# A change to a kernel

A Trainium2 kernel in raw Bass. Each change is traced through the code before it is run; then its result is given, and at the end why.

## The inputs

From the reference program:

~~~python
kernel_name = 'mk_conv_seq_d2_conv_nchw512_5059f5'
~~~

The reference program's inputs, by name, type and shape:

~~~text
x: float32 [8, 512, 128, 128]
L0_conv_w_down: float32 [256, 2, 3, 3]
L0_conv_w_conv: float32 [8, 2]
L0_conv_w_up: float32 [512]
L1_conv_bias: float32 [512]
L1_conv_up_filter: float32 [12]
L1_conv_down_filter: float32 [12]
~~~

## The kernel

This version passes the check below. Parts that the changes do not touch are left out, as marked.

~~~python
from contextlib import ExitStack
import numpy as np
import concourse.bass as bass
from concourse import mybir
ALU = mybir.AluOpType
ACT = mybir.ActivationFunctionType
AX = mybir.AxisListType
F32 = mybir.dt.float32
P = 128
B, CH, H, W = 8, 512, 128, 128
C = CH // 2
CB = C // P
HO, WO = H // 2, W // 2
PX = HO * WO
TAPS = 2 * 3 * 3
K, N = 8, 2
KM_ITERS, EM_ITERS = 10, 10
EPS = 1e-6
FT = 12
UH, UW = 2 * H, 2 * W
SLOPE, GAIN = 0.2, 2.0 ** 0.5
QR = 16
NQ = HO // QR
IN_ROWS = 2 * QR + 1
V_ROWS = 10
T_ROWS = QR - V_ROWS
GR = P // B
G_PX = PX // GR
UNITS = B * CH // 2
GROUPS = UNITS // 2
# ... lines 31 to 64 left out
def build(nc, x, w_down, w_conv, w_up, bias, up_filter, down_filter, consts, out):
    at = constants()[1]
    ctx = ExitStack()
    with ctx:
        def sb(name, shape, dt=F32):
            return ctx.enter_context(nc.sbuf_tensor(name, shape, dt))
        def sem(name):
            return ctx.enter_context(nc.semaphore(name))
        conv_dram = nc.dram_tensor("conv_dram", (B * C, PX), F32, kind="Internal").ap()
        mean_dram = nc.dram_tensor("mean_dram", (B, K, PX), F32, kind="Internal").ap()
        bank = [ctx.enter_context(nc.psum_tensor(f"bank{i}", [P, 512], F32)) for i in range(8)]
        n_small = at["up_taps"][0]
        cst = sb("cst", [P, n_small])
        up_t = sb("up_t", [P, UH])
        down_t = sb("down_t", [P, 2, H])
        up_f = sb("up_f", [P, FT])
        down_f = sb("down_f", [P, FT])
        ones = sb("ones", [P, P])
        w_up_all = sb("w_up_all", [P, CH])
        coef = sb("coef", [P, B * CH])
        bias_all = sb("bias_all", [P, B * CH])
        wc_all = sb("wc_all", [P, K, N])
        def const(name):
            a, b = at[name]
            return cst[:, a:b]
        ident = const("ident")
        number = const("number")
        small_loaded = sem("small_loaded")
        taps_loaded = sem("taps_loaded")
        ready = sem("ready")
        def convolution():
            with ExitStack() as own:
                def sb(name, shape, dt=F32):
                    return own.enter_context(nc.sbuf_tensor(name, shape, dt))
                def sem(name):
                    return own.enter_context(nc.semaphore(name))
# ... lines 101 to 112 left out
                UB = CB * NQ
                order = [(i, kh, kw) for i in range(2) for kh in (1, 0, 2) for kw in (1, 0, 2)]
                def conv_in(n, i, kh, kw, r0, r1):
                    c0 = (1, 0, 1)[kw]
                    return rows_in[n % 2][:, i, 2 * r0 + kh:2 * (r1 - 1) + kh + 1:2, c0:c0 + 2 * (63 if kw == 0 else 64) - 1:2]
                block = own.enter_context(nc.Block())
                @block.sync
                def _(sp):
                    sp.dma_start(cst[:], consts[:, 0:n_small]).then_inc(small_loaded, 16)
                    with nc.allow_non_contiguous_dma(reason="a few small weights"):
                        sp.dma_start(tap_w[:], w_down.rearrange("(b c) i h w -> c b (i h w)", b=CB)).then_inc(small_loaded, 16)
                    sp.dma_start(up_f[:], up_filter.rearrange("(o t) -> o t", o=1).to_broadcast([P, FT])).then_inc(small_loaded, 16)
                    sp.dma_start(down_f[:], down_filter.rearrange("(o t) -> o t", o=1).to_broadcast([P, FT])).then_inc(small_loaded, 16)
                    sp.dma_start(w_up_all[:], w_up.rearrange("(o t) -> o t", o=1).to_broadcast([P, CH])).then_inc(small_loaded, 16)
                    sp.dma_start(wc_all[:].rearrange("p k n -> p (k n)"), w_conv.rearrange("k n -> (k n)").rearrange("(o t) -> o t", o=1).to_broadcast([P, K * N])).then_inc(small_loaded, 16)
                    for b in range(B):
                        sp.dma_start(bias_all[:, b * CH:(b + 1) * CH], bias.rearrange("(o t) -> o t", o=1).to_broadcast([P, CH])).then_inc(small_loaded, 16)
                    sp.dma_start(taps[:], consts[:, n_small:n_small + 2 * FT * UH]).then_inc(taps_loaded, 16)
                    def load(b, n, wait):
                        cb, q = n // NQ, n % NQ
                        if wait is not None:
                            sp.wait_ge(v_done, wait)
                            sp.wait_ge(t_done, wait)
                        lo = 1 if q == 0 else 0
                        src = x[bass.ds(b, 1)] if not isinstance(b, int) else x[b:b + 1]
                        src = src.rearrange("o (b c i) h w -> (o b) c i h w", b=CB, i=2)[cb]
                        sp.dma_start(rows_in[n % 2][:, :, lo:, :],
                                     src[:, :, 2 * QR * q - 1 + lo:2 * QR * (q + 1), :]).then_inc(in_loaded[n % 2], 16)
                    for n in range(UB):
                        load(0, n, n - 1 if n >= 2 else None)
                    with sp.Fori(1, B) as b:
                        for n in range(UB):
                            load(b, n, UB * b + n - 1)
                @block.vector
                def _(v):
                    v.memset(ones[:], 1.0).then_inc(ready, 1)
                    v.wait_ge(small_loaded, 16 * (6 + B))
                    v.tensor_tensor(diag[:], ident[:, None, :].to_broadcast([P, CB * TAPS, P]),
                                    tap_w[:].rearrange("p b t -> p (b t)")[:, :, None].to_broadcast([P, CB * TAPS, P]),
                                    ALU.mult).then_inc(diag_ready, 1)
                    v.wait_ge(taps_loaded, 16)
                    v.tensor_scalar(up_f[:], up_f[:], 2.0, None, ALU.mult).then_inc(ready, 1)
                    v.wait_ge(ready, 2)
                    n = 2
                    for t in range(FT):
                        for mat, f, k in ((up_t[:], up_f, 0), (down_t[:].rearrange("p j o -> p (j o)"), down_f, 1)):
                            where = taps[:, (k * FT + t) * UH:(k * FT + t + 1) * UH]
                            if t == 0:
                                v.tensor_scalar(mat, where, f[:, t:t + 1], None, ALU.mult).then_inc(ready, 1)
                            else:
                                v.wait_ge(ready, n - 1)
                                v.scalar_tensor_tensor(out=mat, in0=where, scalar=f[:, t:t + 1], in1=mat,
                                                       op0=ALU.mult, op1=ALU.add).then_inc(ready, 1)
                            n += 1
                    def unit(b, n, first):
                        cb, q = n // NQ, n % NQ
                        v.wait_ge(in_loaded[n % 2], 16 * (n // 2 + 1) if first else (16 * (UB // 2)) * b + 16 * (n // 2 + 1))
                        if not (first and n < 2):
                            v.wait_ge(conv_stored[n % 2], 16 * (n // 2) if first else (16 * (UB // 2)) * b + 16 * (n // 2))
                        for s, (i, kh, kw) in enumerate(order):
                            r0 = 1 if (q == 0 and kh == 0) else 0
                            dst = conv[n % 2][:, r0:V_ROWS, (1 if kw == 0 else 0):]
                            w = tap_w[:, cb, (i * 3 + kh) * 3 + kw:(i * 3 + kh) * 3 + kw + 1]
                            src = conv_in(n, i, kh, kw, r0, V_ROWS)
                            last = s == TAPS - 1
                            if s == 0:
                                ins = v.tensor_scalar(dst, src, w, None, ALU.mult)
                            else:
                                v.wait_ge(vec_step, (TAPS - 1) * n + s if first else (TAPS - 1) * UB * b + ((TAPS - 1) * n + s))
                                ins = v.scalar_tensor_tensor(out=dst, in0=src, scalar=w, in1=dst, op0=ALU.mult, op1=ALU.add)
                            ins.then_inc(v_done if last else vec_step, 1)
                    for n in range(UB):
                        unit(0, n, True)
                    with v.Fori(1, B) as b:
                        for n in range(UB):
                            unit(b, n, False)
                @block.tensor
                def _(pe):
                    pe.wait_ge(diag_ready, 1)
                    def unit(b, n, first):
                        cb = n // NQ
                        pe.wait_ge(in_loaded[n % 2], 16 * (n // 2 + 1) if first else (16 * (UB // 2)) * b + 16 * (n // 2 + 1))
                        if not (first and n < 2):
                            pe.wait_ge(t_copied, n - 1 if first else UB * b + (n - 1))
                        acc = bank[n % 2][:, 0:T_ROWS * WO].rearrange("p (r w) -> p r w", r=T_ROWS)
                        for s, (i, kh, kw) in enumerate(order):
                            mm = pe.matmul(acc[:, :, (1 if kw == 0 else 0):],
                                           diag[:, cb * TAPS + (i * 3 + kh) * 3 + kw, :],
                                           conv_in(n, i, kh, kw, V_ROWS, QR), start=(s == 0), stop=(s == TAPS - 1),
                                           skip_group_check=True)
                        mm.then_inc(t_done, 1)
                    for n in range(UB):
                        unit(0, n, True)
                    with pe.Fori(1, B) as b:
                        for n in range(UB):
                            unit(b, n, False)
                @block.scalar
                def _(act):
                    def unit(b, n, first):
                        cb, q = n // NQ, n % NQ
                        act.wait_ge(t_done, n + 1 if first else UB * b + (n + 1))
                        if not (first and n < 2):
                            act.wait_ge(conv_stored[n % 2], 16 * (n // 2) if first else (16 * (UB // 2)) * b + 16 * (n // 2))
                        nc.scalar.activation(conv[n % 2][:, V_ROWS:, :].rearrange("p r w -> p (r w)"),
                                             bank[n % 2][:, 0:T_ROWS * WO], ACT.Copy).then_inc(t_copied, 1)
                        act.wait_ge(t_copied, n + 1 if first else UB * b + (n + 1))
                        act.wait_ge(v_done, n + 1 if first else UB * b + (n + 1))
                        rows = conv_dram[cb * P:(cb + 1) * P] if first else conv_dram[bass.ds(C * b + cb * P, P)]
                        act.dma_start(rows[:, q * QR * WO:(q + 1) * QR * WO],
                                      conv[n % 2][:].rearrange("p r w -> p (r w)")).then_inc(conv_stored[n % 2], 16)
                    for n in range(UB):
                        unit(0, n, True)
                    with act.Fori(1, B) as b:
                        for n in range(UB):
                            unit(b, n, False)
                    for i in range(2):
                        act.wait_ge(conv_stored[i], 16 * B * UB // 2)
        def clusters(soh, sohn):
            with ExitStack() as own:
                def sb(name, shape, dt=F32):
                    return own.enter_context(nc.sbuf_tensor(name, shape, dt))
                def sem(name):
                    return own.enter_context(nc.semaphore(name))
                NB = PX // P
# ... lines 237 to 287 left out
                ITERS = KM_ITERS + 1
                STEPS = 11
                block = own.enter_context(nc.Block())
                @block.sync
                def _(sp):
                    for cb in range(CB):
                        sp.dma_start(xx[:, cb, :], conv_dram[cb * P:(cb + 1) * P]).then_inc(xx_loaded, 16)
                @block.vector
                def _(v):
                    n = 0
                    def chain(ins):
                        nonlocal n
                        n += 1
                        ins.then_inc(step, 1)
                        v.wait_ge(step, n)
                    v.wait_ge(xx_loaded, 16 * CB)
# ... lines 304 to 310 left out
                    for cb in range(CB):
                        v.tensor_scalar(xs[:, cb, :], xx[:, cb, :], mn[:, cb:cb + 1], rng[:, cb:cb + 1],
                                        ALU.subtract, ALU.mult).then_inc(xs_ready, 1)
                    v.tensor_copy(wgt[:].rearrange("p b k -> p (b k)"), const("first_points")).then_inc(w_ready, 1)
                    for i in range(CB):
# ... lines 316 to 324 left out
                    with v.Fori(0, ITERS) as r:
                        m = 0
                        def chain_r(ins):
                            nonlocal m
                            m += 1
                            ins.then_inc(step, 1)
                            v.wait_ge(step, r * STEPS + (base + m))
                        v.wait_ge(xc_ready, r + 1)
# ... lines 333 to 373 left out
                    chain(v.tensor_tensor(same[:], same[:], const("before").rearrange("p (k j) -> p k j", k=K), ALU.mult))
# ... lines 375 to 386 left out
                def _(pe):
                    for t in range(NB * CB // 4):
                        cb, b0 = t % CB, 4 * (t // CB)
                        pe.wait_ge(xs_ready, cb + 1)
                        if t >= 4:
                            pe.wait_ge(tr_copied, t - 3)
                        for j in range(4):
                            mm = pe.transpose(bank[4 + t % 4][:, j * P:(j + 1) * P], xs[:, cb, (b0 + j) * P:(b0 + j + 1) * P], ident)
                        mm.then_inc(tr_ready, 1)
                    pe.wait_ge(tr_copied, NB * CB // 4)
                    for i in range(CB):
                        for t in range(NB):
                            mm = pe.matmul(bank[i][:, 0:C], xs_t[:, t, i * P:(i + 1) * P], xs_t[:, t, :],
                                           start=(t == 0), stop=(t == NB - 1))
                        mm.then_inc(gram_mm, 1)
                    pe.wait_ge(ready, 1)
                    with pe.Fori(0, ITERS) as r:
                        pe.wait_ge(w_ready, r + 2)
                        for i in range(CB):
                            for j in range(CB):
                                mm = pe.matmul(bank[2][:, i * K:(i + 1) * K], gram[:, j, i * P:(i + 1) * P], wgt[:, j, :],
                                               start=(j == 0), stop=(j == CB - 1))
                        mm.then_inc(xc_ready, 1)
                        pe.wait_ge(wx_ready, r + 1)
                        for j in range(CB):
                            mm = pe.matmul(bank[3][:, 0:K], ones[:], wx[:, j, :], start=(j == 0), stop=(j == CB - 1))
                        mm.then_inc(c2_ready, 1)
                        pe.wait_ge(oh_ready, r + 1)
                        for j in range(CB):
                            mm = pe.matmul(bank[4][:, 0:K], ones[:], oh[:, j, :], start=(j == 0), stop=(j == CB - 1))
                        mm.then_inc(cnt_ready, 1)
                    pe.wait_ge(w_ready, ITERS + 2)
                    for t in range(8):
                        if t >= 2:
                            pe.wait_ge(cl_copied, t - 1)
                        for j in range(CB):
                            mm = pe.matmul(bank[t % 2][0:K, :], ohn[:, j, :], xx[:, j, t * 512:(t + 1) * 512],
                                           start=(j == 0), stop=(j == CB - 1))
                        mm.then_inc(cl_mm, 1)
                    pe.wait_ge(sd_ready, 1)
                    pe.matmul(bank[5][:, 0:K], ones[0:K, :], spread_d[:], start=True, stop=True).then_inc(sp_bcast, 1)
                    pe.wait_ge(soh_ready, 1)
                    for j in range(CB):
                        mm = pe.matmul(bank[6][:, 0:K], ones[:], soh[:, j, :], start=(j == 0), stop=(j == CB - 1))
                    mm.then_inc(scnt_ready, 1)
                @block.scalar
                def _(act):
                    for t in range(NB * CB // 4):
                        cb, b0 = t % CB, 4 * (t // CB)
                        act.wait_ge(tr_ready, t + 1)
                        nc.scalar.activation(xs_t[:, b0:b0 + 4, cb * P:(cb + 1) * P],
                                             bank[4 + t % 4][:].rearrange("p (t c) -> p t c", t=4), ACT.Copy).then_inc(tr_copied, 1)
                    for t in range(8):
                        act.wait_ge(cl_mm, t + 1)
                        nc.scalar.activation(cl[:, t * 512:(t + 1) * 512], bank[t % 2][0:K, :], ACT.Copy).then_inc(cl_copied, 1)
                    act.wait_ge(cl_mean, 1)
                    nc.scalar.activation(xs[0:K, 0, :], cl[:], ACT.Square, bias=cl_neg[:, 0:1],
                                         accum_out=spread[:, 0:1]).then_inc(cl_spread, 1)
        def cluster_means(sohn):
            with ExitStack() as own:
                def sb(name, shape, dt=F32):
                    return own.enter_context(nc.sbuf_tensor(name, shape, dt))
                def sem(name):
                    return own.enter_context(nc.semaphore(name))
# ... lines 451 to 456 left out
                T = PX // 512
                block = own.enter_context(nc.Block())
                @block.sync
                def _(sp):
                    for b in range(B):
                        if b >= 2:
                            sp.wait_ge(cm_mm, T * (b - 1))
                        sp.dma_start(xb[b % 2][:], conv_dram[b * C:(b + 1) * C].rearrange("(j c) p -> c j p", j=CB)).then_inc(xb_loaded[b % 2], 16)
                @block.tensor
                def _(pe):
                    for b in range(B):
                        pe.wait_ge(xb_loaded[b % 2], 16 * (b // 2 + 1))
                        for t in range(T):
                            u = b * T + t
                            if u >= 4:
                                pe.wait_ge(cm_copied, u - 3)
                            for j in range(CB):
                                mm = pe.matmul(bank[u % 4][0:K, :], sohn[:, j, :], xb[b % 2][:, j, t * 512:(t + 1) * 512],
                                               start=(j == 0), stop=(j == CB - 1))
                            mm.then_inc(cm_mm, 1)
                @block.scalar
                def _(act):
                    for b in range(B):
                        if b >= 2:
                            act.wait_ge(cm_stored[b % 2], 16 * (b // 2))
                        for t in range(T):
                            u = b * T + t
                            act.wait_ge(cm_mm, u + 1)
                            nc.scalar.activation(cm[b % 2][:, t * 512:(t + 1) * 512], bank[u % 4][0:K, :], ACT.Copy).then_inc(cm_copied, 1)
                        act.wait_ge(cm_copied, T * (b + 1))
                        act.dma_start(mean_dram[b], cm[b % 2][:]).then_inc(cm_stored[b % 2], 16)
                    for i in range(2):
                        act.wait_ge(cm_stored[i], 16 * B // 2)
        def mixture(soh):
            with ExitStack() as own:
                def sb(name, shape, dt=F32):
                    return own.enter_context(nc.sbuf_tensor(name, shape, dt))
                def sem(name):
                    return own.enter_context(nc.semaphore(name))
                NK = N * K
# ... lines 497 to 544 left out
                @block.sync
                def _(sp):
                    for b in range(B):
                        sp.dma_start(data[b * GR:(b + 1) * GR], mean_dram[b].rearrange("k (g p) -> g k p", g=GR)).then_inc(data_loaded, 16)
                @block.vector
                def _(v):
                    n = 0
                    def chain(ins, wait=True):
                        nonlocal n
                        n += 1
                        ins.then_inc(step, 1)
                        if wait:
                            v.wait_ge(step, n)
# ... lines 558 to 573 left out
                    PER = 1 + (NK - N) + 3 + N + 4 + 8
                    with v.Fori(0, EM_ITERS) as r:
                        m = 0
                        def chain_r(ins, wait=True):
                            nonlocal m
                            m += 1
                            ins.then_inc(step, 1)
                            if wait:
                                v.wait_ge(step, r * PER + (base + m))
# ... lines 583 to 600 left out
                        chain_r(v.tensor_tensor(top[:], maha[:, 0, :], maha[:, 1, :], ALU.max))
                        v.tensor_tensor(maha[:], maha[:], top[:, None, :].to_broadcast([P, N, G_PX]), ALU.subtract).then_inc(shifted, 1)
                        v.wait_ge(expd, r + 1)
                        chain_r(v.tensor_tensor(top[:], resp[:, 0, :], resp[:, 1, :], ALU.add))
# ... lines 605 to 652 left out
                def _(pe):
                    pe.wait_ge(data_loaded, 16 * B)
                    pe.matmul(bank[0][:, 0:K], const("first_of_batch"), data[:, :, 0], start=True, stop=True)
                    pe.matmul(bank[0][:, K:NK], const("last_of_batch"), data[:, :, G_PX - 1], start=True, stop=True)
                    pe.wait_ge(moments, 1)
                    pe.matmul(bank[1][:, 0:K], const("same_batch"), sums[:, 0:K], start=True, stop=True).then_inc(moments_mm, 1)
                    pe.wait_ge(moments, 2)
                    pe.matmul(bank[2][:, 0:K], const("same_batch"), sums[:, K:2 * K], start=True, stop=True).then_inc(moments_mm, 1)
                    with pe.Fori(0, EM_ITERS) as r:
                        pe.wait_ge(partial, r * (4 * K + 1) + (4 * K + 1))
                        pe.matmul(bank[3][:, 0:2 * NK + N], const("same_batch"), sums[:], start=True, stop=True).then_inc(total, 1)
                    pe.wait_ge(y_ready, 1)
                    pe.transpose(bank[4][0:K, 0:P], y[:], ident)
                    for j in range(CB):
                        mm = pe.transpose(bank[5][0:K, j * P:(j + 1) * P], soh[:, j, :], ident)
                    mm.then_inc(yt_mm, 1)
                    pe.wait_ge(yb_ready, 1)
                    for b in range(B):
                        if b >= 2:
                            pe.wait_ge(gate_used, b - 1)
                        pe.matmul(bank[b % 2][:, 0:C], y_b[:, b, :], soh_t[:], start=True, stop=True).then_inc(gate_mm, 1)
                @block.scalar
                def _(act):
                    with act.Fori(0, EM_ITERS) as r:
                        act.wait_ge(params, r + 1)
                        nc.scalar.activation(lvar[:], var[:], ACT.Ln).then_inc(logs, 1)
                        nc.scalar.activation(lwts[:], wts[:], ACT.Ln).then_inc(logs, 1)
                        for k in range(K):
                            for i in range(N):
                                nc.scalar.activation(sq[:, i * K + k, :], data[:, k, :], ACT.Square,
                                                     bias=mu_neg[:, i * K + k:i * K + k + 1]).then_inc(squared, 1)
                        act.wait_ge(shifted, r + 1)
                        nc.scalar.activation(resp[:], maha[:], ACT.Exp).then_inc(expd, 1)
                    act.wait_ge(z_ready, 1)
                    nc.scalar.activation(y[:], z[:], ACT.Exp, scale=-1.0).then_inc(e_ready, 1)
        def resample():
            with ExitStack() as own:
                def sb(name, shape, dt=F32):
                    return own.enter_context(nc.sbuf_tensor(name, shape, dt))
                def sem(name):
                    return own.enter_context(nc.semaphore(name))
                img = [sb(f"img{i}", [P, 4, W]) for i in range(2)]
                low = [sb(f"low{i}", [HO, 2, WO]) for i in range(2)]
                low_v = [sb(f"low_v{i}", [P, H]) for i in range(2)]
                xin = [sb(f"xin{i}", [P, 2, W]) for i in range(2)]
                up1 = [sb(f"up1_{i}", [P, 2, UH]) for i in range(2)]
                act_t = [sb(f"act_t{i}", [P, 2, UH]) for i in range(2)]
                act_l = [[sb(f"act_l{i}_{j}", [P, 2, UH]) for j in range(2)] for i in range(2)]
                dn1 = [sb(f"dn1_{i}", [P, 2, 2, W]) for i in range(2)]
                res = [sb(f"res{i}", [P, 4, W]) for i in range(2)]
                img_loaded = [sem(f"img_loaded{i}") for i in range(2)]
                low_loaded = [sem(f"low_loaded{i}") for i in range(2)]
                res_stored = [sem(f"res_stored{i}") for i in range(2)]
                biased = sem("biased")
                b1_mm = sem("b1_mm")
                b1_out = sem("b1_out")
                b2_mm = sem("b2_mm")
                x_ready = sem("x_ready")
                u1_mm = sem("u1_mm")
                u1_out = sem("u1_out")
                u2_mm = sem("u2_mm")
                slope_out = sem("slope_out")
                leaky_out = sem("leaky_out")
                d1_mm = sem("d1_mm")
                d1_out = sem("d1_out")
                d2_mm = sem("d2_mm")
                res_ready = sem("res_ready")
                images = x.rearrange("b c h w -> h (b c) w")
                results = out.rearrange("b c h w -> h (b c) w")
                lows = conv_dram.rearrange("c (h w) -> h c w", h=HO)
                FIRST, LAST = -2, UNITS + 2
                LOOP0, LOOP1 = 8, UNITS - 4
                def schedule(eng, slot):
                    for u in range(FIRST, LOOP0):
                        slot(u, 0, u)
                    with eng.Fori(LOOP0 // 4, LOOP1 // 4) as r:
                        for m in range(4):
                            slot(None, r, m)
                    for u in range(LOOP1, LAST + 1):
                        slot(u, 0, u)
                def has(u, lag):
                    return u is None or 0 <= u - lag < UNITS
                def cnt(u, r, m, k, per=1, of=1):
                    if u is not None:
                        return (u + k) // of * per
                    return r * (4 // of * per) + (m + k) // of * per
                block = own.enter_context(nc.Block())
                @block.sync
                def _(sp):
                    def slot(u, r, m):
                        if m % 2 or not has(u, -4):
                            return
                        p = (m // 2) % 2
                        g4 = cnt(u, r, m, 4, per=4, of=2)
                        g2 = cnt(u, r, m, 4, per=2, of=2)
                        used = cnt(u, r, m, 2)
                        if u is None:
                            g4, g2, used = sp.snap(g4), sp.snap(g2), sp.snap(used)
                        if not (u is not None and u < 0):
                            sp.wait_ge(x_ready, used)
                        sp.dma_start(img[p][:], images[:, bass.ds(g4, 4), :] if u is None else images[:, g4:g4 + 4, :]).then_inc(img_loaded[p], 16)
                        sp.dma_start(low[p][:], lows[:, bass.ds(g2, 2), :] if u is None else lows[:, g2:g2 + 2, :]).then_inc(low_loaded[p], 16)
                    slot(-4, 0, -4)
                    schedule(sp, slot)
                @block.gpsimd
                def _(pool):
                    def slot(u, r, m):
                        if m % 2 or not has(u, -2):
                            return
                        p = ((m + 2) // 2) % 2
                        pool.wait_ge(img_loaded[p], cnt(u, r, m, 2 + 4, per=16, of=4))
                        g4 = cnt(u, r, m, 2, per=4, of=2)
                        bg = bias_all[:, bass.ds(g4, 4)] if u is None else bias_all[:, g4:g4 + 4]
                        nc.gpsimd.tensor_tensor(img[p][:], img[p][:], bg[:, :, None].to_broadcast([P, 4, W]), ALU.add).then_inc(biased, 1)
                    schedule(pool, slot)
                @block.tensor
                def _(pe):
                    pe.wait_ge(ready, 2 + 2 * FT)
                    def slot(u, r, m):
                        group = m % 2 == 0 and has(u, -2)
                        p = m % 2
                        if group:
                            q = ((m + 2) // 2) % 2
                            pe.wait_ge(low_loaded[q], cnt(u, r, m, 2 + 4, per=16, of=4))
                            if not (u is not None and u < 0):
                                pe.wait_ge(x_ready, cnt(u, r, m, 2))
                            pe.matmul(bank[0][:, 0:H], low[q][:].rearrange("p c w -> p (c w)"), const("lin")[0:HO],
                                      start=True, stop=True).then_inc(b1_mm, 1)
                        if has(u, 0):
                            pe.wait_ge(x_ready, cnt(u, r, m, 1))
                            if not (u is not None and u < 1):
                                pe.wait_ge(u1_out, cnt(u, r, m, 0))
                            for i in range(2):
                                mm = pe.matmul(bank[1][:, i * UH:(i + 1) * UH], xin[p][:, i, :], up_t[:], start=True, stop=True)
                            mm.then_inc(u1_mm, 1)
                        if has(u, 1):
                            pe.wait_ge(u1_out, cnt(u, r, m, 0))
                            for j in range(2):
                                if not (u is not None and u < 2):
                                    pe.wait_ge(leaky_out, cnt(u, r, m, -1, per=2) + (j - 1))
                                pe.matmul(bank[2 + j][:], up_t[:, j * P:(j + 1) * P], up1[1 - p][:].rearrange("p i h -> p (i h)"),
                                          start=True, stop=True).then_inc(u2_mm, 1)
                        if has(u, 2):
                            pe.wait_ge(leaky_out, cnt(u, r, m, -1, per=2))
                            if not (u is not None and u < 3):
                                pe.wait_ge(d1_out, cnt(u, r, m, -2))
                            for k in range(2):
                                for i in range(2):
                                    for j in range(2):
                                        mm = pe.matmul(bank[4][:, (k * 2 + i) * W:(k * 2 + i + 1) * W],
                                                       act_l[p][j][:, i, k * P:(k + 1) * P], down_t[:, j, :],
                                                       start=(j == 0), stop=(j == 1))
                            mm.then_inc(d1_mm, 1)
                        if has(u, 3):
                            pe.wait_ge(d1_out, cnt(u, r, m, -2))
                            if not (u is not None and u < 4):
                                pe.wait_ge(res_ready, cnt(u, r, m, -3))
                            for k in range(2):
                                mm = pe.matmul(bank[5][:, 0:2 * W], down_t[:, k, :], dn1[1 - p][:, k].rearrange("p i w -> p (i w)"),
                                               start=(k == 0), stop=(k == 1))
                            mm.then_inc(d2_mm, 1)
                        if group:
                            pe.wait_ge(b1_out, cnt(u, r, m, 4, of=2))
                            pe.matmul(bank[0][:, 0:2 * W], low_v[q][:], const("lin_pair"), start=True, stop=True).then_inc(b2_mm, 1)
                    schedule(pe, slot)
                @block.scalar
                def _(act):
                    def slot(u, r, m):
                        p = m % 2
                        if m % 2 == 0 and has(u, -2):
                            q = ((m + 2) // 2) % 2
                            act.wait_ge(b1_mm, cnt(u, r, m, 4, of=2))
                            nc.scalar.activation(low_v[q][:], bank[0][:, 0:H], ACT.Copy).then_inc(b1_out, 1)
                        if has(u, 0):
                            act.wait_ge(u1_mm, cnt(u, r, m, 1))
                            nc.scalar.activation(up1[p][:].rearrange("p i h -> p (i h)"), bank[1][:], ACT.Copy).then_inc(u1_out, 1)
                        if has(u, 1):
                            for j in range(2):
                                act.wait_ge(u2_mm, cnt(u, r, m, 0, per=2) + (j - 1))
                                if not (u is not None and u < 2):
                                    act.wait_ge(leaky_out, cnt(u, r, m, -1, per=2) + (j - 1))
                                nc.scalar.activation(act_t[j][:].rearrange("p i h -> p (i h)"), bank[2 + j][:], ACT.Copy,
                                                     scale=SLOPE * GAIN).then_inc(slope_out, 1)
                        if has(u, 2):
                            act.wait_ge(d1_mm, cnt(u, r, m, -1))
                            nc.scalar.activation(dn1[p][:].rearrange("p k i w -> p (k i w)"), bank[4][:], ACT.Copy).then_inc(d1_out, 1)
                        if has(u, 3):
                            v = (m - 3) % 4
                            act.wait_ge(d2_mm, cnt(u, r, m, -2))
                            if v % 2 == 0 and not (u is not None and u < 7):
                                act.wait_ge(res_stored[v // 2], cnt(u, r, m, -3, per=16, of=4))
                            nc.scalar.activation(res[v // 2][:, 2 * (v % 2):2 * (v % 2) + 2, :].rearrange("p i w -> p (i w)"),
                                                 bank[5][:, 0:2 * W], ACT.Copy).then_inc(res_ready, 1)
                            if v % 2 == 1:
                                act.wait_ge(res_ready, cnt(u, r, m, -2))
                                g4 = (u - 4) * 2 if u is not None else r * 8 + (m - 4) * 2
                                act.dma_start(results[:, bass.ds(g4, 4), :] if u is None else results[:, g4:g4 + 4, :],
                                              res[v // 2][:]).then_inc(res_stored[v // 2], 16)
                    schedule(act, slot)
                    for i in range(2):
                        act.wait_ge(res_stored[i], 16 * GROUPS // 2)
                @block.vector
                def _(v):
                    def slot(u, r, m):
                        if has(u, -1):
                            n = (m + 1) % 4
                            v.wait_ge(b2_mm, cnt(u, r, m, 3, of=2))
                            v.wait_ge(biased, cnt(u, r, m, 3, of=2))
                            if not (u is not None and u < 1):
                                v.wait_ge(u1_mm, cnt(u, r, m, 0))
                            for i in range(2):
                                c0 = cnt(u, r, m, 1, per=2)
                                c0 = c0 + i
                                cf = coef[:, bass.ds(c0, 1)] if u is None else coef[:, c0:c0 + 1]
                                ins = v.scalar_tensor_tensor(out=xin[n % 2][:, i, :], in0=bank[0][:, (n % 2) * W:(n % 2 + 1) * W], scalar=cf,
                                                             in1=img[n // 2][:, 2 * (n % 2) + i, :], op0=ALU.mult, op1=ALU.add)
                            ins.then_inc(x_ready, 1)
                        if has(u, 1):
                            for j in range(2):
                                v.wait_ge(slope_out, cnt(u, r, m, 0, per=2) + (j - 1))
                                if not (u is not None and u < 3):
                                    v.wait_ge(d1_mm, cnt(u, r, m, -2))
                                v.scalar_tensor_tensor(out=act_l[1 - m % 2][j][:].rearrange("p i h -> p (i h)"), in0=bank[2 + j][:],
                                                       scalar=GAIN, in1=act_t[j][:].rearrange("p i h -> p (i h)"),
                                                       op0=ALU.mult, op1=ALU.max).then_inc(leaky_out, 1)
                    schedule(v, slot)
        soh = sb("soh", [P, CB, K])
        sohn = sb("sohn", [P, CB, K])
        convolution()
# ... lines 882 to 885 left out
_NAMES = ["x", "L0_conv_w_down", "L0_conv_w_conv", "L0_conv_w_up", "L1_conv_bias", "L1_conv_up_filter", "L1_conv_down_filter"]
def kernel(**inputs):
# ... lines 888 to 891 left out
    for name in _NAMES:
        a = np.ascontiguousarray(inputs[name])
        arrays[f"in_{name}"] = a
        args.append(nc.dram_tensor(f"in_{name}", a.shape, mybir.dt.from_np(a.dtype), kind="ExternalInput").ap())
    a = constants()[0]
    arrays["in_consts"] = a
    args.append(nc.dram_tensor("in_consts", a.shape, F32, kind="ExternalInput").ap())
    out = nc.dram_tensor("out_0", (B, CH, H, W), F32, kind="ExternalOutput").ap()
# ... lines 900 to 903 left out
~~~

## The check

Each version is built for the chip and then run in the instruction-level simulator with its race detector on. The run must end, and the outputs must be finite and agree with the reference within bounds. A version can fail by a data race, a semaphore race, a deadlock, NaN or inf, wrong values, a read of memory that it has not written, or a refusal by the build. The simulator fills memory that was never written with NaN and refuses most reads of bytes that still belong to an earlier tile.

## Change 1, to the kernel above

~~~diff
--- before.py
+++ after.py
@@ -6,6 +6,7 @@
 ACT = mybir.ActivationFunctionType
 AX = mybir.AxisListType
 F32 = mybir.dt.float32
+F32R = mybir.dt.float32r
 P = 128
 B, CH, H, W = 8, 512, 128, 128
 C = CH // 2
@@ -77,6 +78,10 @@
         cst = sb("cst", [P, n_small])
         up_t = sb("up_t", [P, UH])
         down_t = sb("down_t", [P, 2, H])
+        up_h = sb("up_h", [P, UH], F32R)
+        up_l = sb("up_l", [P, UH], F32R)
+        down_h = sb("down_h", [P, 2, H], F32R)
+        down_l = sb("down_l", [P, 2, H], F32R)
         up_f = sb("up_f", [P, FT])
         down_f = sb("down_f", [P, FT])
         ones = sb("ones", [P, P])
@@ -164,6 +169,12 @@
                                 v.scalar_tensor_tensor(out=mat, in0=where, scalar=f[:, t:t + 1], in1=mat,
                                                        op0=ALU.mult, op1=ALU.add).then_inc(ready, 1)
                             n += 1
+                    v.wait_ge(ready, n)
+                    for full, high in ((up_t, up_h), (down_t, down_h)):
+                        v.tensor_copy(high[:], full[:]).then_inc(ready, 1)
+                    v.wait_ge(ready, n + 2)
+                    for full, high, rest in ((up_t, up_h, up_l), (down_t, down_h, down_l)):
+                        v.tensor_tensor(rest[:], full[:], high[:].bitcast(F32), ALU.subtract).then_inc(ready, 1)
                     def unit(b, n, first):
                         cb, q = n // NQ, n % NQ
                         v.wait_ge(in_loaded[n % 2], 16 * (n // 2 + 1) if first else (16 * (UB // 2)) * b + 16 * (n // 2 + 1))
@@ -694,11 +705,15 @@
                 img = [sb(f"img{i}", [P, 4, W]) for i in range(2)]
                 low = [sb(f"low{i}", [HO, 2, WO]) for i in range(2)]
                 low_v = [sb(f"low_v{i}", [P, H]) for i in range(2)]
-                xin = [sb(f"xin{i}", [P, 2, W]) for i in range(2)]
-                up1 = [sb(f"up1_{i}", [P, 2, UH]) for i in range(2)]
+                x_sum = [sb(f"x_sum{i}", [P, 2, W]) for i in range(2)]
+                x_h = [sb(f"x_h{i}", [P, 2, W], F32R) for i in range(2)]
+                x_l = [sb(f"x_l{i}", [P, 2, W], F32R) for i in range(2)]
+                up1_h = [sb(f"up1_h{i}", [P, 2 * UH], F32R) for i in range(2)]
+                up1_l = [sb(f"up1_l{i}", [P, 2 * UH], F32R) for i in range(2)]
                 act_t = [sb(f"act_t{i}", [P, 2, UH]) for i in range(2)]
                 act_l = [[sb(f"act_l{i}_{j}", [P, 2, UH]) for j in range(2)] for i in range(2)]
-                dn1 = [sb(f"dn1_{i}", [P, 2, 2, W]) for i in range(2)]
+                dn1_h = [sb(f"dn1_h{i}", [P, 2, 2 * W], F32R) for i in range(2)]
+                dn1_l = [sb(f"dn1_l{i}", [P, 2, 2 * W], F32R) for i in range(2)]
                 res = [sb(f"res{i}", [P, 4, W]) for i in range(2)]
                 img_loaded = [sem(f"img_loaded{i}") for i in range(2)]
                 low_loaded = [sem(f"low_loaded{i}") for i in range(2)]
@@ -707,13 +722,17 @@
                 b1_mm = sem("b1_mm")
                 b1_out = sem("b1_out")
                 b2_mm = sem("b2_mm")
+                x_summed = sem("x_summed")
+                x_high = sem("x_high")
                 x_ready = sem("x_ready")
                 u1_mm = sem("u1_mm")
+                u1_high = sem("u1_high")
                 u1_out = sem("u1_out")
                 u2_mm = sem("u2_mm")
                 slope_out = sem("slope_out")
                 leaky_out = sem("leaky_out")
                 d1_mm = sem("d1_mm")
+                d1_high = sem("d1_high")
                 d1_out = sem("d1_out")
                 d2_mm = sem("d2_mm")
                 res_ready = sem("res_ready")
@@ -767,7 +786,7 @@
                     schedule(pool, slot)
                 @block.tensor
                 def _(pe):
-                    pe.wait_ge(ready, 2 + 2 * FT)
+                    pe.wait_ge(ready, 2 + 2 * FT + 4)
                     def slot(u, r, m):
                         group = m % 2 == 0 and has(u, -2)
                         p = m % 2
@@ -783,15 +802,17 @@
                             if not (u is not None and u < 1):
                                 pe.wait_ge(u1_out, cnt(u, r, m, 0))
                             for i in range(2):
-                                mm = pe.matmul(bank[1][:, i * UH:(i + 1) * UH], xin[p][:, i, :], up_t[:], start=True, stop=True)
+                                for k, (a, f) in enumerate(((x_h, up_h), (x_h, up_l), (x_l, up_h))):
+                                    mm = pe.matmul(bank[1][:, i * UH:(i + 1) * UH], a[p][:, i, :], f[:], start=(k == 0), stop=(k == 2))
                             mm.then_inc(u1_mm, 1)
                         if has(u, 1):
                             pe.wait_ge(u1_out, cnt(u, r, m, 0))
                             for j in range(2):
                                 if not (u is not None and u < 2):
                                     pe.wait_ge(leaky_out, cnt(u, r, m, -1, per=2) + (j - 1))
-                                pe.matmul(bank[2 + j][:], up_t[:, j * P:(j + 1) * P], up1[1 - p][:].rearrange("p i h -> p (i h)"),
-                                          start=True, stop=True).then_inc(u2_mm, 1)
+                                for k, (f, a) in enumerate(((up_h, up1_h), (up_l, up1_h), (up_h, up1_l))):
+                                    mm = pe.matmul(bank[2 + j][:], f[:, j * P:(j + 1) * P], a[1 - p][:], start=(k == 0), stop=(k == 2))
+                                mm.then_inc(u2_mm, 1)
                         if has(u, 2):
                             pe.wait_ge(leaky_out, cnt(u, r, m, -1, per=2))
                             if not (u is not None and u < 3):
@@ -808,8 +829,9 @@
                             if not (u is not None and u < 4):
                                 pe.wait_ge(res_ready, cnt(u, r, m, -3))
                             for k in range(2):
-                                mm = pe.matmul(bank[5][:, 0:2 * W], down_t[:, k, :], dn1[1 - p][:, k].rearrange("p i w -> p (i w)"),
-                                               start=(k == 0), stop=(k == 1))
+                                for i, (f, a) in enumerate(((down_h, dn1_h), (down_l, dn1_h), (down_h, dn1_l))):
+                                    mm = pe.matmul(bank[5][:, 0:2 * W], f[:, k, :], a[1 - p][:, k, :],
+                                                   start=(k == 0 and i == 0), stop=(k == 1 and i == 2))
                             mm.then_inc(d2_mm, 1)
                         if group:
                             pe.wait_ge(b1_out, cnt(u, r, m, 4, of=2))
@@ -825,7 +847,7 @@
                             nc.scalar.activation(low_v[q][:], bank[0][:, 0:H], ACT.Copy).then_inc(b1_out, 1)
                         if has(u, 0):
                             act.wait_ge(u1_mm, cnt(u, r, m, 1))
-                            nc.scalar.activation(up1[p][:].rearrange("p i h -> p (i h)"), bank[1][:], ACT.Copy).then_inc(u1_out, 1)
+                            nc.scalar.activation(up1_h[p][:], bank[1][:], ACT.Copy).then_inc(u1_high, 1)
                         if has(u, 1):
                             for j in range(2):
                                 act.wait_ge(u2_mm, cnt(u, r, m, 0, per=2) + (j - 1))
@@ -835,7 +857,7 @@
                                                      scale=SLOPE * GAIN).then_inc(slope_out, 1)
                         if has(u, 2):
                             act.wait_ge(d1_mm, cnt(u, r, m, -1))
-                            nc.scalar.activation(dn1[p][:].rearrange("p k i w -> p (k i w)"), bank[4][:], ACT.Copy).then_inc(d1_out, 1)
+                            nc.scalar.activation(dn1_h[p][:].rearrange("p k w -> p (k w)"), bank[4][:], ACT.Copy).then_inc(d1_high, 1)
                         if has(u, 3):
                             v = (m - 3) % 4
                             act.wait_ge(d2_mm, cnt(u, r, m, -2))
@@ -861,12 +883,24 @@
                             if not (u is not None and u < 1):
                                 v.wait_ge(u1_mm, cnt(u, r, m, 0))
                             for i in range(2):
-                                c0 = cnt(u, r, m, 1, per=2)
-                                c0 = c0 + i
+                                c0 = cnt(u, r, m, 1, per=2) + i
                                 cf = coef[:, bass.ds(c0, 1)] if u is None else coef[:, c0:c0 + 1]
-                                ins = v.scalar_tensor_tensor(out=xin[n % 2][:, i, :], in0=bank[0][:, (n % 2) * W:(n % 2 + 1) * W], scalar=cf,
+                                ins = v.scalar_tensor_tensor(out=x_sum[n % 2][:, i, :], in0=bank[0][:, (n % 2) * W:(n % 2 + 1) * W], scalar=cf,
                                                              in1=img[n // 2][:, 2 * (n % 2) + i, :], op0=ALU.mult, op1=ALU.add)
-                            ins.then_inc(x_ready, 1)
+                            ins.then_inc(x_summed, 1)
+                        if has(u, 3):
+                            v.wait_ge(d1_high, cnt(u, r, m, -2))
+                            v.tensor_tensor(dn1_l[1 - m % 2][:].rearrange("p k w -> p (k w)"), bank[4][:],
+                                            dn1_h[1 - m % 2][:].rearrange("p k w -> p (k w)").bitcast(F32), ALU.subtract).then_inc(d1_out, 1)
+                        if has(u, -1):
+                            v.wait_ge(x_summed, cnt(u, r, m, 2))
+                            v.tensor_copy(x_h[n % 2][:], x_sum[n % 2][:]).then_inc(x_high, 1)
+                        if has(u, 0):
+                            v.wait_ge(u1_high, cnt(u, r, m, 1))
+                            v.tensor_tensor(up1_l[m % 2][:], bank[1][:], up1_h[m % 2][:].bitcast(F32), ALU.subtract).then_inc(u1_out, 1)
+                        if has(u, -1):
+                            v.wait_ge(x_high, cnt(u, r, m, 2))
+                            v.tensor_tensor(x_l[n % 2][:], x_sum[n % 2][:], x_h[n % 2][:].bitcast(F32), ALU.subtract).then_inc(x_ready, 1)
                         if has(u, 1):
                             for j in range(2):
                                 v.wait_ge(slope_out, cnt(u, r, m, 0, per=2) + (j - 1))
~~~

### Trace

1. The diff, hunk by hunk.
 - A dtype name `F32R` is added.
 - Four shared SBUF tensors appear: `up_h`, `up_l` as [P, 256], and `down_h`, `down_l` as [P, 2, 128]. That is 4 KiB per partition.
 - In `convolution`, the vector stream adds two copies and two subtractions, with four more increments of `ready`.
 - In `resample`, `xin`, `up1` and `dn1` give way to `x_sum`, `x_h`, `x_l`, `up1_h`, `up1_l`, `dn1_h`, `dn1_l`.
 - New semaphores are `x_summed`, `x_high`, `u1_high` and `d1_high`.
 - The tensor stream waits for `ready` at `2 + 2 * FT + 4`, and three matmul stages become three products each (banks 1, 2/3, 5).
 - The scalar stream now increments `u1_high` and `d1_high` in place of `u1_out` and `d1_out`.
 - The vector slot splits the x step into sum, high and low. Between those parts it places the low parts of dn1 (bank 4) and up1 (bank 1), which now carry `d1_out` and `u1_out`.

2. The filter split. `ready` gets 1 from the memset, 1 from the `up_f` scale and 2 * 12 from the tap loop, so 26. `n` starts at 2 and gains 24, so `v.wait_ge(ready, n)` waits for 26. The copies bring it to 28, matching `n + 2`, and the subtractions to 30. The tensor engine's `2 + 2 * FT + 4` is 30. Each `_l` tensor reads its `_h` only after 28. The same-engine read-after-write is covered by that wait.

3. Operands. `up1_h[p][:]` is [P, 512] and meets `bank[1][:]` at [P, 512]. `dn1_h` viewed as "p (k w)" is [P, 512] against bank 4. Each new vector instruction has one PSUM input at most and writes SBUF, so the one-PSUM-input rule holds. Matmul outputs stay inside one bank: 512 fp32 columns in banks 2 and 3, 256 in bank 5 and in each half of bank 1. Both operands of each new product are float32r. The Trainium skill does not give a size rule for float32r matmuls that these shapes would break. The space total cannot be formed from the printed lines, and the growth is small.

4. Accumulation groups. In bank 1 the group for `i=0` finishes all three products before `i=1` starts, so clearing the bank's written bits cannot disturb an open group. In bank 5 one group covers six products, started only at `k == 0 and i == 0`. Those are in order.

5. Is `x_sum` overwritten while still in use? Slot u writes unit u+1 into the buffer of unit u-1 after `v.wait_ge(u1_mm, u)`. The tensor engine raised that only after `x_ready >= u`, which follows the last read of unit u-1's sum. The same wait protects `x_h` and `x_l`. No overlap.

6. The moved waits need the streams run from the start of `resample`. `FIRST` is -2.
 - Slot -2, tensor: `group` is true, the `x_ready` wait is skipped because u < 0, and `b1_mm` becomes 1. Scalar copies `low_v` and `b1_out` becomes 1. Tensor then brings `b2_mm` to 1.
 - Slot -2, gpsimd: `biased` becomes 1. Vector: `has(-2, -1)` is false.
 - Slot -1, vector: `has(-1, -1)` is true. `b2_mm >= 1` and `biased >= 1` hold. The sum gives `x_summed` = 1, the copy `x_high` = 1. `has(-1, 0)` is false, so no `u1_high` wait. The low part gives `x_ready` = 1. Tensor and scalar have nothing in this odd slot.

7. Slot 0, vector. `b2_mm >= (0+3)//2` = 1 and `biased >= 1` hold; u < 1 skips the `u1_mm` wait. Unit 1's sum raises `x_summed` to 2. `has(0, 3)` is false. `v.wait_ge(x_summed, 2)` passes and `x_high` becomes 2. Then comes `if has(u, 0): v.wait_ge(u1_high, cnt(u, r, m, 1))`, which is `u1_high >= 1`. The instruction that raises `x_ready` to 2 stands behind this wait in the same stream.

8. Who raises `u1_high` to 1? Only the scalar slot 0 copy of bank 1. Scalar slot 0 first meets `act.wait_ge(b1_mm, cnt(u, r, m, 4, of=2))`, which is 2, and afterwards `act.wait_ge(u1_mm, 1)`. Both values come from tensor slot 0.

9. Tensor slot 0. `group` is true, since m is 0 and `has(0, -2)` holds. `low_loaded[q]` is loaded for the second group: sync's slot -2 issues that load without an `x_ready` wait, so it arrives. Next is `if not (u is not None and u < 0): pe.wait_ge(x_ready, cnt(u, r, m, 2))`, that is `x_ready >= 2`. The matmul that raises `b1_mm` to 2 and the bank 1 matmuls that raise `u1_mm` to 1 both follow this wait in program order.

10. Could another increment meet `x_ready >= 2`? The only `then_inc(x_ready, 1)` is on the `x_l` subtraction, once per unit. Unit 0 gave 1 in slot -1; unit 1 is the instruction of step 7 that has not been reached. The circle is therefore tensor waiting for `x_ready` 2, vector waiting for `u1_high` 1, and scalar waiting for `b1_mm` 2 (and, past that, `u1_mm` 1). Before the change, `x_ready` 2 was raised directly on the sum in vector slot 0, with no need for tensor slot 0. Could the tensor engine's reordering help? It only pulls weight loads ahead; matmuls keep order, and a semaphore wait at the sequencer stands in front of them.

11. Remaining places, briefly. The dn1 path: vector slot u waits `d1_high >= u-2`, raised by scalar slot u-1, then raises `d1_out` to u-2, which tensor slot u needs. That count agrees. Bank 4 is rewritten in tensor slot u after `d1_out >= u-2`, so the vector read is covered. Bank 1 is rewritten after `u1_out >= u`, likewise covered, and scalar and vector reads of it are ordered by `u1_high`. The partly omitted parts of `convolution`, `constants`, `cluster_means` and `kernel` do not bear on the circle.

12. Weighing. Operand legality for float32r is a small residual doubt at build time, and no race is visible before slot 0. The wait circle in slot 0 of `resample` depends on no timing, so it is met on every schedule. The forecast is that the run stops with the tensor, scalar and vector streams waiting on each other, before any output is stored.

Verdict before the run: it deadlocks (chance of passing: 2 in 100).

### Result

The version deadlocked.

~~~text
DeadlockException: Deadlock detected!
simulate(): machine quiescent with 37 timeline(s) still parked — deadlock:
  core 0 I-2825: parked on SemWait { wait: SyncWait { sync_type: semaphore, id: 171, ant_name: Some("x_ready"), wait_mode: sem_ge_imm, wait_value: Some(2), wait_reg: None }, receive_overhead_ns: 0 }
  core 0 I-2886: parked on SemWait { wait: SyncWait { sync_type: semaphore, id: 159, ant_name: Some("img_loaded0"), wait_mode: sem_ge_imm, wait_value: Some(32), wait_reg: None }, receive_overhead_ns: 35 }
  core 0 I-2933: parked on SemWait { wait: SyncWait { sync_type: semaphore, id: 171, ant_name: Some("x_ready"), wait_mode: sem_ge_imm, wait_value: Some(2), wait_reg: None }, receive_overhead_ns: 29 }
[cut]
~~~

## Why change 1 failed

Another version passed the same check. Against the failing version:

~~~diff
--- before.py
+++ after.py
@@ -768,7 +768,7 @@
                         if u is None:
                             g4, g2, used = sp.snap(g4), sp.snap(g2), sp.snap(used)
                         if not (u is not None and u < 0):
-                            sp.wait_ge(x_ready, used)
+                            sp.wait_ge(x_summed, used)
                         sp.dma_start(img[p][:], images[:, bass.ds(g4, 4), :] if u is None else images[:, g4:g4 + 4, :]).then_inc(img_loaded[p], 16)
                         sp.dma_start(low[p][:], lows[:, bass.ds(g2, 2), :] if u is None else lows[:, g2:g2 + 2, :]).then_inc(low_loaded[p], 16)
                     slot(-4, 0, -4)
@@ -794,7 +794,7 @@
                             q = ((m + 2) // 2) % 2
                             pe.wait_ge(low_loaded[q], cnt(u, r, m, 2 + 4, per=16, of=4))
                             if not (u is not None and u < 0):
-                                pe.wait_ge(x_ready, cnt(u, r, m, 2))
+                                pe.wait_ge(x_summed, cnt(u, r, m, 2))
                             pe.matmul(bank[0][:, 0:H], low[q][:].rearrange("p c w -> p (c w)"), const("lin")[0:HO],
                                       start=True, stop=True).then_inc(b1_mm, 1)
                         if has(u, 0):
~~~

The rule comes from the code: a wait may not stand before the work that its own producer needs. In slot 0, the tensor stream has `group` true. It meets `pe.wait_ge(x_ready, cnt(u, r, m, 2))`, value 2, before the matmul that raises `b1_mm` to 2 and before the bank 1 matmuls that raise `u1_mm` to 1.

The change moved `x_ready` from the sum to the `x_l` subtraction. In vector slot 0 that instruction stands behind `v.wait_ge(u1_high, cnt(u, r, m, 1))`, value 1. Scalar raises `u1_high` only after `b1_mm` reaches 2 and `u1_mm` reaches 1. All three streams wait for ever.

The message shows two instructions parked on `x_ready` at 2; likely these are the tensor stream and sync slot 0, whose `used` is also 2. `img_loaded0` at 32 is the gpsimd wait of slot 2, a consequence.

The printed repair makes the tensor stream's `group` wait, and the sync stream's wait before its loads, stand on `x_summed`. Vector raises that to 2 before its `u1_high` wait, so the circle opens. It is a cure: the `bank[0]` overwrite needs only the sum to have read the bank. The failing kernel's predecessor was protected because `x_ready` stood on the sum itself.

By the code, a chip would hang too, as these in-order waits have no other producer; not run. The Trainium skill names unsatisfiable semaphore waits as a usual cause of hangs.

The trace in hindsight. The forecast was right. Step 7 decided it by placing the second `x_ready` increment behind `u1_high >= 1`; steps 8 to 10 closed the circle. Recounted: `b1_mm` is (0 + 4) // 2 = 2, `u1_mm` 1 and `x_ready` 0 + 2 = 2, as the trace says. The trace does not mention that sync slot 0 also waits for `x_ready` 2, but that wait is outside the circle: tensor slot 0 uses the load issued in sync slot -2. The float32r doubt left in step 12 is settled as far as the build goes, since the version was built and simulated. Step 11 rests on no left-out line for the circle.

To carry over. When a semaphore's increment is moved to a later instruction in a software-pipelined stream, list every stream that waits on it and check, from the first slots, that none of the waits now added before that increment needs work standing behind the waiter. A wait that only protects the earlier read should follow the earlier instruction's semaphore.
